# A change to a kernel

A Trainium2 kernel in Tile. Each change is traced through the code before it is run; then its result is given, and at the end why.

## The inputs

From the reference program:

~~~python
kernel_name = 'mk_adj_resnorm_d4_adj_128_351ec7'
~~~

The reference program's inputs, by name, type and shape:

~~~text
x: float32 [4096, 128]
adj: float32 [4096, 4096]
L0_gnn_W: float32 [128, 128]
L0_gnn_a: float32 [256, 1]
L1_gnn_W0: float32 [3, 128, 256]
L1_gnn_b0: float32 [256]
L1_gnn_W1: float32 [3, 256, 128]
L1_gnn_b1: float32 [128]
L2_gnn_weight: float32 [128, 128]
L2_gnn_att_src: float32 [1, 4, 32]
L2_gnn_att_dst: float32 [1, 4, 32]
L2_gnn_bias: float32 [128]
L3_gnn_W_self: float32 [128, 128]
L3_gnn_W_neigh: float32 [128, 128]
~~~

## The kernel

This version passes the check below. Parts that the changes do not touch are left out, as marked.

~~~python
from collections import deque
from contextlib import ExitStack
import numpy as np
import concourse.bass as bass
import concourse.tile as tile
from concourse import mybir
from concourse.masks import make_identity
from concourse._compat import with_exitstack
F32 = mybir.dt.float32
BF16 = mybir.dt.bfloat16
I32 = mybir.dt.int32
AF = mybir.ActivationFunctionType
ALU = mybir.AluOpType
AX = mybir.AxisListType
PSUM = bass.MemoryType.PSUM
P = 128
IB = 512
TB = IB // P
WB = 2 * IB
OWN, OWN4 = 704, 576
LN_EPS = 1e-5
ALPHA = 0.2
E_MAX = 60.0
GAP = 64.0
@with_exitstack
def adj_resnorm_d4(ctx: ExitStack, tc: tile.TileContext, x_in, xT_in, adj, adjT, w0g, w0gT, a0, w1a, b1a,
                   w1b, b1b, w2, w2T, att_src, att_dst, b2, w3s, w3n, out):
    nc = tc.nc
    N, F = x_in.shape
    NT = N // P
    NB = N // IB
    NW = N // WB
    HID = w1a.shape[2]
    HH = HID // P
    H = att_src.shape[1]
    FO = F // H
    const = ctx.enter_context(tc.tile_pool(name="const", bufs=1))
    state = ctx.enter_context(tc.tile_pool(name="state", bufs=1))
    small = ctx.enter_context(tc.tile_pool(name="small", bufs=3))
    def load_const(src, shape, name):
        t = const.tile(shape, F32, name=name)
        nc.scalar.dma_start(t, src)
        return t
    x = state.tile([P, NT, F], F32, name="x")
    xT = state.tile([P, N], F32, name="xT")
# ... lines 46 to 53 left out
    ATS = load_const(att_src.rearrange("o h f -> (h f) o"), [P, 1], "ATS")
    ATD = load_const(att_dst.rearrange("o h f -> (h f) o"), [P, 1], "ATD")
    B2R = load_const(b2.to_broadcast([P, F]), [P, F], "B2R")
    W2S = const.tile([P, F + H], F32, name="W2S")
    nc.scalar.dma_start(W2S[:, 0:F], w2T)
    W3 = const.tile([P, 2, F], F32, name="W3")
    nc.scalar.dma_start(W3[:, 0, :], w3n)
    nc.scalar.dma_start(W3[:, 1, :], w3s)
    ident = const.tile([P, P], F32, name="ident")
    make_identity(nc, ident)
    eps = const.tile([P, 1], F32, name="eps")
    nc.vector.memset(eps, LN_EPS)
    ones = const.tile([P, 1], F32, name="ones")
    nc.vector.memset(ones, 1.0)
    rdeg = const.tile([P, NT], F32, name="rdeg")
    mv = const.tile([P, NT, 2], F32, name="mv")
    es = const.tile([P, NT, H], F32, name="es")
    cs = const.tile([P, NT, H], F32, name="cs")
    deg = const.tile([P, NT, NW + 1], F32, name="deg")
    flag = const.tile([1, 1], I32, name="flag")
    WD = const.tile([P, 96], F32, name="WD")
    selD = const.tile([96, H, P], BF16, name="selD")
    def later_constants(psum, name):
        with tc.tile_pool(name="setup", bufs=1) as pool:
            att = pool.tile([P, 2, H], F32, name="att")
# ... lines 79 to 84 left out
            pw = psum.tile([P, 2, H], F32, name=name)
# ... lines 86 to 89 left out
            rows = pool.tile([96, H], F32, name="rows")
# ... lines 91 to 93 left out
            mean = pool.tile([P, P], F32, name="mean")
            nc.vector.memset(mean, 1.0 / F)
            pw = psum.tile([P, 2 * F], F32, name=name)
            nc.tensor.matmul(pw, mean, W3.rearrange("p s f -> p (s f)"), start=True, stop=True)
            nc.vector.tensor_sub(W3.rearrange("p s f -> p (s f)"), W3.rearrange("p s f -> p (s f)"), pw)
    def chunk(pool, src, ib, c, name="chunk"):
        t = pool.tile([P, TB, IB], F32, name=name)
        nc.sync.dma_start(t, src[ib, c])
        return t
    def transpose4(pool, name, src):
        p = pool.tile([P, TB, P], F32, name=name)
        for k in range(TB):
            nc.tensor.transpose(p[:, k, :], src(k), ident)
        return p
    def stats(r, t):
        st = small.tile([P, 6], F32, name="st")
        nc.vector.bn_stats(st, r)
        nc.vector.bn_aggr(mv[:, t, :], st)
    def normalize(r, ts):
        s = small.tile([P, len(ts)], F32, name="rstd")
        nc.scalar.activation(s, mv[:, ts[0]:ts[-1] + 1, 1], AF.Sqrt, bias=eps)
        nc.vector.reciprocal(s, s)
        for k, t in enumerate(ts):
            nc.vector.tensor_scalar(r[:, k, :], r[:, k, :], mv[:, t, 0:1], s[:, k:k + 1],
                                    op0=ALU.subtract, op1=ALU.mult)
    def normalize_x(g, pool, name):
        normalize(x[:, g * TB:(g + 1) * TB, :], range(g * TB, (g + 1) * TB))
        p = transpose4(pool, name, lambda k: x[:, g * TB + k, :])
        nc.scalar.copy(xT[:, g * IB:(g + 1) * IB], p.rearrange("p k i -> p (k i)"))
    def layer0_general(ps_acc, ps_tr, ps_mm):
        nc.scalar.dma_start(xT, xT_in)
        nc.scalar.dma_start(x, x_in.rearrange("(t p) f -> p t f", p=P))
        with tc.tile_pool(name="g0", bufs=1) as l0:
            hw = state.tile([P, NT, F], F32, name="hw", tag="v")
            ep = l0.tile([P, N], F32, name="ep")
            em = l0.tile([P, N], F32, name="em")
            with tc.tile_pool(name="g0a", bufs=2) as l0a, tc.tile_pool(name="g0ld", bufs=4) as ld:
                u = l0a.tile([P, NT, 2], F32, name="u", bufs=1)
                for g in range(NB):
                    blk = slice(g * IB, (g + 1) * IB)
                    pT = ps_acc.tile([P, IB], F32, name="pacc")
                    nc.tensor.matmul(pT, W0, xT[:, blk], start=True, stop=True)
                    hwT = l0a.tile([P, IB], F32, name="hwT")
                    nc.scalar.copy(hwT, pT)
                    pn = ps_mm.tile([P, TB, F], F32, name="pmm")
# ... lines 139 to 142 left out
                    pu = ps_tr.tile([P, TB, 2], F32, name="ptr")
# ... lines 144 to 146 left out
                up = l0a.tile([P, NT, 2, 3], BF16, name="up", bufs=1)
                un = l0a.tile([P, NT, 2, 3], BF16, name="un", bufs=1)
# ... lines 149 to 154 left out
                sel = l0a.tile([6, 2, P], F32, name="sel", bufs=1)
# ... lines 156 to 158 left out
                for ib in range(NB):
                    pe = ps_acc.tile([6, IB], F32, name="pacc")
                    for c in range(NB):
                        a = chunk(ld, adjT, ib, c)
                        pos = l0a.tile([P, TB, IB], BF16, name="pos")
                        neg = l0a.tile([P, TB, IB], BF16, name="neg")
# ... lines 165 to 172 left out
                    parts = l0a.tile([6, IB], F32, name="parts")
                    nc.scalar.copy(parts, pe)
                    for s, e in ((0, ep), (1, em)):
                        pb = ps_mm.tile([P, IB], F32, name="pmm")
# ... lines 177 to 180 left out
                lo = l0a.tile([P, 2], F32, name="lo", bufs=1)
# ... lines 182 to 186 left out
            with tc.tile_pool(name="g0r", bufs=2) as l0r:
                for t in range(NT):
                    a = l0r.tile([P, N], F32, name="arow")
                    nc.sync.dma_start(a.rearrange("p (w i) -> p w i", w=NW), adj[:, t // 2, :, t % 2, :].rearrange("w p i -> p w i"))
                    s = l0r.tile([P, N], F32, name="s")
                    m = small.tile([P, 1], F32, name="m")
                    mq = small.tile([P, 4], F32, name="mq")
                    nc.vector.scalar_tensor_tensor(s, a, 0.0, ep, op0=ALU.is_gt, op1=ALU.mult)
                    for h in range(4):
                        q = slice(h * N // 4, (h + 1) * N // 4)
                        sn = l0r.tile([P, N // 4], F32, name="sn")
# ... lines 198 to 202 left out
                    z = small.tile([P, 1], F32, name="zr")
# ... lines 204 to 206 left out
                    gT = l0r.tile([P, NT, P], F32, name="gT", bufs=1)
                    po = ps_acc.tile([P, F], F32, name="pacc")
# ... lines 209 to 217 left out
    def layer0(ld, ps_acc, ps_tr, ps_mm):
        with tc.tile_pool(name="l0", bufs=1) as l0, tc.tile_pool(name="l0w", bufs=2) as l0w, \
                tc.tile_pool(name="l0k", bufs=3) as l0k, \
                tc.tile_pool(name="ps_den", bufs=2, space=PSUM) as ps_den:
            hw = state.tile([P, NT, F], F32, name="hw", tag="v")
            numT = state.tile([P, N], F32, name="numT", tag="yn")
            edges = xT
            u = l0.tile([P, NT, 2], F32, name="u")
            both = l0.tile([P, NT, 32], BF16, name="both")
            xp = l0.tile([P, NT, 32], BF16, name="xp")
            e = l0.tile([P, NT], F32, name="e")
            xe = l0.tile([P, NT], F32, name="xe")
            den = l0.tile([P, NT], F32, name="den")
            bad = l0.tile([P, NB * NB + 2], F32, name="bad")
            sel = l0.tile([P, 2], F32, name="sel")
# ... lines 233 to 238 left out
            def split3(dst, col, v):
                for part in range(3):
                    nc.vector.tensor_copy(dst[:, :, col + part], v)
                    if part < 2:
                        nc.vector.tensor_sub(v, v, dst[:, :, col + part])
            WA = l0.tile([P, F + 2], F32, name="WA")
            pw = ps_mm.tile([P, 2], F32, name="pmm")
# ... lines 246 to 248 left out
            for g in range(NB):
                tb = slice(g * TB, (g + 1) * TB)
                for half in range(2):
                    two = slice(g * TB + 2 * half, g * TB + 2 * half + 2)
                    pn = ps_mm.tile([P, 2, F + 2], F32, name="pmm")
# ... lines 254 to 260 left out
            def masks(a):
                pos = l0w.tile([P, TB, IB], BF16, name="pos", bufs=4)
                nc.vector.tensor_scalar(pos, a, 0.0, None, op0=ALU.is_gt)
                return pos
            def edge_sums(pe, pos, j, wgt, first, last):
                for k in range(TB):
                    nc.tensor.matmul(pe[32 * k:32 * k + 32, :], wgt[:, j * TB + k, :], pos[:, k, :],
                                     start=first, stop=last)
            def columns(parts):
                pc = ps_tr.tile([P, TB, 2], F32, name="ptr")
                for k in range(TB):
                    nc.tensor.matmul(pc[:, k, :], parts[:, k * P:(k + 1) * P], sel, start=True, stop=True)
                return pc
            def product(p, j, a, first, last):
                for k in range(TB):
                    nc.tensor.matmul(p, hw[:, j * TB + k, :], a[:, k, :], start=first and k == 0,
                                     stop=last and k == TB - 1)
            def diagonal(i, p, pe, a, pos):
                product(p, i, a, i == 0, True)
                edge_sums(pe, pos, i, xp, True, True)
                nc.scalar.copy(numT[:, i * IB:(i + 1) * IB], p)
                nc.scalar.copy(edges[:, i * IB:(i + 1) * IB], pe)
            def add(i, p, pe):
                for acc, part in ((numT, p), (edges, pe)):
                    blk = acc[:, i * IB:(i + 1) * IB]
                    nc.vector.tensor_add(blk, part, blk)
            def above(i, kept):
                p = ps_acc.tile([P, IB], F32, name="pacc")
                pe = ps_mm.tile([P, IB], F32, name="pmm")
                for n, (j, a) in enumerate(kept):
                    edge_sums(pe, masks(a), j, xp, n == 0, n == len(kept) - 1)
                    product(p, j, a, n == 0, n == len(kept) - 1)
                add(i, p, pe)
            rest = None
            kept = {}
            for i in range(NB):
                tb = slice(i * TB, (i + 1) * TB)
                p = None
                pe = ps_den.tile([P, IB], F32, name="pden")
# ... lines 300 to 302 left out
                for n, j in enumerate(order):
# ... lines 304 to 311 left out
                    junk = l0w.tile([P, TB, IB], BF16, name="junk", bufs=1)
# ... lines 313 to 317 left out
                    if j <= i and p is None and n > 0:
                        p = ps_acc.tile([P, IB], F32, name="pacc")
# ... lines 320 to 326 left out
                parts = l0w.tile([P, IB], F32, name="parts")
# ... lines 328 to 343 left out
            def finish(i):
                tb = slice(i * TB, (i + 1) * TB)
                nc.vector.tensor_add(den[:, tb], columns(edges[:, i * IB:(i + 1) * IB])[:, :, 1], den[:, tb])
                z = small.tile([P, TB], F32, name="z")
                nc.vector.tensor_scalar_max(z, den[:, tb], 1e-27)
                nc.vector.reciprocal(z, z)
                nc.vector.scalar_tensor_tensor(z, den[:, tb], 0.0, z, op0=ALU.is_gt, op1=ALU.mult)
                q = transpose4(ps_tr, "ptr", lambda k: numT[:, (i * TB + k) * P:(i * TB + k + 1) * P])
                for k in range(TB):
                    t = i * TB + k
                    nc.vector.scalar_tensor_tensor(x[:, t, :], q[:, k, :], z[:, k:k + 1], x[:, t, :],
                                                   op0=ALU.mult, op1=ALU.add)
                    stats(x[:, t, :], t)
                normalize_x(i, ps_tr, "ptr")
# ... lines 358 to 361 left out
            for i in range(NB - 3):
                p = None
                for j in range(i + 3, NB):
                    a = chunk(ld, adjT, i, j)
                    if p is None:
                        p = ps_acc.tile([P, IB], F32, name="pacc")
                        pe = ps_den.tile([P, IB], F32, name="pden")
                    edge_sums(pe, masks(a), j, xp, j == i + 3, j == NB - 1)
                    product(p, j, a, j == i + 3, j == NB - 1)
                    if i == 0 and j == i + 3:
                        late.pop(0)()
                        todo += late_done.pop(0)
                    elif todo:
                        finished.append(todo.pop(0))
                        finish(finished[-1])
                add(i, p, pe)
                todo.append(i)
                if late:
                    late.pop(0)()
                    todo += late_done.pop(0)
            for i in todo:
                finish(i)
                finished.append(i)
            total = small.tile([P, 2], F32, name="total")
            nc.vector.tensor_reduce(total[:, 0:1], bad, AX.X, ALU.add)
            nc.vector.tensor_scalar(total[:, 1:2], total[:, 0:1], 0.0, None, op0=ALU.not_equal)
            pb = ps_mm.tile([1, 2], F32, name="pmm")
            nc.tensor.matmul(pb, ones, total, start=True, stop=True)
            nc.vector.tensor_copy(flag, pb[:, 1:2])
        return finished
    def network(usual):
        with ExitStack() as whole:
            enter = lambda **kw: whole.enter_context(tc.tile_pool(reuse_waits="tile", **kw))
            with ExitStack() as first, ExitStack() as l1h_pool:
                ps_acc, ps_tr, ps_mm = [first.enter_context(tc.tile_pool(name=n, bufs=2, space=PSUM, reuse_waits="tile"))
                                        for n in ("ps_acc", "ps_tr", "ps_mm")]
                if not usual:
                    layer0_general(ps_acc, ps_tr, ps_mm)
                    finished = list(range(NB))
# ... lines 401 to 403 left out
                dv = state.tile([96, N], BF16, name="dv")
                l1w = l1h_pool.enter_context(tc.tile_pool(name="l1w", bufs=2, reuse_waits="tile"))
                l1h = l1h_pool.enter_context(tc.tile_pool(name="l1h", bufs=1, reuse_waits="tile"))
                W1A = l1h.tile([P, 3, HID], F32, name="W1A")
                nc.scalar.dma_start(W1A, w1a.rearrange("k p f -> p k f"))
                W1B = l1h.tile([P, 3 * HH, F], F32, name="W1B")
                nc.scalar.dma_start(W1B, w1b.rearrange("k (h p) f -> p (k h) f", p=P))
                def elu(dst, p, bias):
                    r = l1w.tile([P, IB], F32, name="elu_r")
                    n = l1w.tile([P, IB], F32, name="elu_n")
                    nc.scalar.activation(r, p, AF.Relu, bias=bias)
                    nc.vector.tensor_scalar(n, p, bias, 0.0, op0=ALU.add, op1=ALU.min)
                    nc.scalar.activation(n, n, AF.Exp)
                    nc.vector.scalar_tensor_tensor(dst, n, -1.0, r, op0=ALU.add, op1=ALU.add)
                def propagate(stationary, order=range(NB), beside=None):
                    for ib in range(NB):
                        p = ps_acc.tile([P, IB], F32, name="pacc")
                        for n, c in enumerate(order):
                            a = chunk(ld, adjT, ib, c)
                            for k in range(TB):
                                nc.tensor.matmul(p, stationary(c * TB + k), a[:, k, :], start=n == 0 and k == 0,
                                                 stop=n == NB - 1 and k == TB - 1)
                            if beside and n == 0:
                                beside(p, ib)
                        yield ib, slice(ib * IB, (ib + 1) * IB), p
                t1 = state.tile([P, NT, F], F32, name="t1", tag="yn")
                t1T = l1h.tile([P, N], F32, name="t1T")
                hT = l1h.tile([P, HH, N], F32, name="hT")
                wd = l1h.tile([P, HH, F], F32, name="wd")
                nc.vector.tensor_sub(wd, W1B[:, 0:HH, :], W1B[:, 2 * HH:3 * HH, :])
                w2x = l1h.tile([P, HH, F], F32, name="w2x")
                nc.vector.tensor_scalar_mul(w2x, W1B[:, 2 * HH:3 * HH, :], 2.0)
                for ib, blk, p in propagate(lambda jt: x[:, jt, :], finished):
                    nc.scalar.copy(t1T[:, blk], p)
                    q = transpose4(ps_tr, "ptr", lambda k: t1T[:, (ib * TB + k) * P:(ib * TB + k + 1) * P])
                    nc.vector.tensor_copy(t1[:, ib * TB:(ib + 1) * TB, :], q)
                v = state.tile([P, NT, F], F32, name="v")
                for ib, blk, p in propagate(lambda jt: t1[:, jt, :]):
                    t2T = l1w.tile([P, IB], F32, name="t2T")
                    nc.vector.scalar_tensor_tensor(t2T, p, 2.0, xT[:, blk], op0=ALU.mult, op1=ALU.subtract)
                    for hh in range(HH):
                        ph = ps_mm.tile([P, IB], F32, name="pmm")
# ... lines 446 to 448 left out
                    q = ps_tr.tile([P, TB, F], F32, name="ptr")
# ... lines 450 to 454 left out
                w = state.tile([P, NT, F], F32, name="w", tag="yn")
                h0T = xT
                def times_w1(p, ib):
                    for hh in range(HH):
                        nc.tensor.matmul(p, W1B[:, HH + hh, :], hT[:, hh, ib * IB:(ib + 1) * IB], start=False, stop=False)
                for ib, blk, p in propagate(lambda jt: v[:, jt, :], beside=times_w1):
                    lvT = l1w.tile([P, IB], F32, name="t2T")
                    nc.scalar.copy(lvT, p)
                    q = transpose4(ps_tr, "ptr", lambda k: lvT[:, k * P:(k + 1) * P])
                    nc.vector.tensor_copy(w[:, ib * TB:(ib + 1) * TB, :], q)
                    ph = ps_mm.tile([P, IB], F32, name="pmm")
                    for hh in range(HH):
                        nc.tensor.matmul(ph, wd[:, hh, :], hT[:, hh, blk], start=hh == 0, stop=hh == HH - 1)
                    nc.scalar.copy(h0T[:, blk], ph)
            ps_nd = enter(name="ps_nd", bufs=1, space=PSUM)
            ps_a = [enter(name="ps_a", bufs=1, space=PSUM)]
            ps_p = enter(name="ps_p", bufs=1, space=PSUM)
            ps_x = enter(name="ps_x", bufs=1, space=PSUM)
            hc = state.tile([P, NT, H, FO], F32, name="hc", tag="v")
            y = xT.rearrange("p (t f) -> p t f", f=F)
            first_sums = ExitStack()
            ps_first = first_sums.enter_context(tc.tile_pool(name="ps_first", bufs=1, space=PSUM, reuse_waits="tile"))
            l2w = enter(name="l2w", bufs=1)
            def block_end(ib, p):
                blk = slice(ib * IB, (ib + 1) * IB)
                tb = slice(ib * TB, (ib + 1) * TB)
                oT = l2w.tile([P, IB], F32, name="oT", tag="z")
                rn = l2w.tile([P, 2, IB], F32, name="rn", tag="nd")
                r, n = rn[:, 0, :], rn[:, 1, :]
                nc.vector.tensor_add(oT, p, h0T[:, blk])
                nc.vector.tensor_scalar(n, oT, B1B, 0.0, op0=ALU.add, op1=ALU.min)
                nc.scalar.activation(n, n, AF.Exp)
                nc.scalar.activation(r, oT, AF.Relu, bias=B1B)
                nc.vector.scalar_tensor_tensor(oT, n, -1.0, r, op0=ALU.add, op1=ALU.add)
                yield
                q = transpose4(ps_x, "px", lambda k: oT[:, k * P:(k + 1) * P])
                yield
                nc.vector.tensor_add(x[:, tb, :], q, x[:, tb, :])
                for t in range(ib * TB, (ib + 1) * TB):
                    stats(x[:, t, :], t)
                s = small.tile([P, TB], F32, name="rstd")
                m = small.tile([P, TB], F32, name="mean")
                nc.scalar.activation(s, mv[:, tb, 1], AF.Sqrt, bias=eps)
                nc.vector.reciprocal(s, s)
                nc.vector.scalar_tensor_tensor(m, mv[:, tb, 0], -1.0, s, op0=ALU.mult, op1=ALU.mult)
                for k in range(TB):
                    r = x[:, ib * TB + k, :]
                    nc.scalar.activation(r, r, AF.Identity, bias=m[:, k:k + 1], scale=s[:, k:k + 1])
                yield
                q = transpose4(ps_x, "px", lambda k: x[:, ib * TB + k, :])
                yield
                nc.scalar.copy(xT[:, blk], q.rearrange("p k i -> p (k i)"))
                nc.scalar.activation(m[:, 0:1], m[:, 0:1], AF.Exp, scale=0.0)
                nc.gpsimd.tensor_tensor(x[:, tb, :], x[:, tb, :], B2R[:, None, :].to_broadcast([P, TB, F]), ALU.add)
                for half in range(2):
                    two = slice(ib * TB + 2 * half, ib * TB + 2 * half + 2)
                    pn = ps_x.tile([P, 2, F + H], F32, name="px")
                    for k in range(2):
                        t = ib * TB + 2 * half + k
                        nc.tensor.matmul(pn[:, k, :], xT[:, t * P:(t + 1) * P], W2S, start=True, stop=True)
                    yield
                    nc.scalar.activation(cs[:, two, :], pn[:, :, F:F + H], AF.Exp, scale=0.2)
                    nc.scalar.activation(es[:, two, :], pn[:, :, F:F + H], AF.Exp, scale=0.8)
                    for k in range(2):
                        t = ib * TB + 2 * half + k
                        nc.vector.tensor_mul(hc[:, t], pn[:, k, 0:F].rearrange("p (h f) -> p h f", f=FO),
                                             cs[:, t, :][:, :, None].to_broadcast([P, H, FO]))
                ended.append(ib)
            def block_targets(ib):
                blk = slice(ib * IB, (ib + 1) * IB)
                pd = ps_x.tile([96, IB], F32, name="px")
                nc.tensor.matmul(pd, WD, xT[:, blk], start=True, stop=True)
                yield
                nc.scalar.activation(pd, pd, AF.Exp, scale=-0.8)
                nc.scalar.copy(dv[:, blk], pd)
                yield
                nc.vector.tensor_sub(pd, pd, dv[:, blk])
                nc.scalar.copy(dv[32:64, blk], pd[32:64, :])
                nc.scalar.copy(dv[64:96, blk], pd[64:96, :])
                nc.vector.tensor_sub(pd[64:96, :], pd[64:96, :], dv[64:96, blk])
                nc.scalar.copy(dv[64:96, blk], pd[64:96, :])
            def weights(nt, head, den):
                return cs[:, nt, head:head + 1].to_broadcast([P, FO]) if den else hc[:, nt, head, :]
            class Pass:
                def __init__(self, blocks, heads):
                    self.blocks, self.heads = blocks, heads
                    self.parts = [(h, b) for h in heads for b in blocks]
                    self.wide = len(blocks) == 2
                    self.mp, self.half = blocks[0] // 2, blocks[0] % 2
                    self.D, self.made = None, 0
                    self.sums = ps_nd
                def load(self, nt):
                    if self.wide:
                        if nt % 2 == 0:
                            self.a2 = ld.tile([P, 2, WB], F32, name="chunk")
                            nc.sync.dma_start(self.a2, adj[self.mp, nt // 2])
                        a = self.a2[:, nt % 2, :]
                        ap = ps_a[nt % len(ps_a)].tile([P, WB], F32, name="a")
                    else:
                        if nt % 4 == 0:
                            self.a2 = ld.tile([P, 2, WB], F32, name="chunk").rearrange("p r (t i) -> p r t i", t=2)
                            for r in range(2):
                                nc.sync.dma_start(self.a2[:, r], adj[self.mp, nt // 2 + r, :, :, self.half * IB:(self.half + 1) * IB])
                        if nt % 2 == 0:
                            self.ap2 = ps_a[nt // 2 % 2].tile([P, WB], F32, name="a").rearrange("p (t i) -> p t i", t=2)
                            s = self.mp + self.half
                            for k in range(2):
                                nc.scalar.activation(self.ap2[:, k, :], self.a2[:, nt // 2 % 2, k, :], AF.Copy,
                                                     accum_out=deg[:, nt + k, s:s + 1])
                        return self.a2[:, nt // 2 % 2, nt % 2, :], self.ap2[:, nt % 2, :]
                    nc.scalar.activation(ap, a, AF.Copy, accum_out=deg[:, nt, self.mp:self.mp + 1])
                    return a, ap
                def targets(self, parts=range(4)):
                    if self.D is None:
                        self.D = l2w.tile([P, 4, IB], F32, name="D", bufs=2)
                    size = 2 if self in passes[2:4] else 1
                    for some in (parts[i:i + size] for i in range(0, len(parts), size)):
                        ds = []
                        for q, (pool, name) in zip(some, ((ps_x, "px"), (ps_p, "pp"))):
                            head, block = self.parts[q]
                            ds.append(pool.tile([P, IB], F32, name=name))
                            nc.tensor.matmul(ds[-1], selD[:, head, :], dv[:, block * IB:(block + 1) * IB], start=True, stop=True)
                        yield
                        for q, d in zip(some, ds):
                            nc.scalar.copy(self.D[:, q, :], d)
                            self.made += 1
                def step(self, nt, a, ap):
                    assert self.made == 4
                    tau = l2w.tile([P, 4, IB], F32, name="tau", bufs=4)
                    tau2 = l2w.tile([P, 4, IB], F32, name="tau2", bufs=4)
                    n = 2 if self.wide else 1
                    flat = lambda t: t.rearrange("p q i -> p (q i)")
                    for q in range(0, 4, n):
                        head = self.parts[q][0]
                        nc.vector.scalar_tensor_tensor(flat(tau[:, q:q + n]), flat(self.D[:, q:q + n]),
                                                       es[:, nt, head:head + 1], ap, op0=ALU.max, op1=ALU.mult)
                    if self.wide:
                        t, t2 = flat(tau), flat(tau2)
                        nc.vector.tensor_tensor(t2[:, 0:OWN], t[:, 0:OWN], ap[:, 0:OWN], ALU.mult)
                        nc.gpsimd.tensor_tensor(t2[:, OWN:WB], t[:, OWN:WB], a[:, OWN:WB], ALU.mult)
                        nc.gpsimd.tensor_tensor(t2[:, WB:2 * WB], t[:, WB:2 * WB], a, ALU.mult)
                    else:
                        own = OWN4 // 2
                        rep = lambda v, q: v[:, None, :].to_broadcast([P, q, v.shape[1]])
                        nc.vector.tensor_tensor(tau2[:, 0:2, 0:own], tau[:, 0:2, 0:own], rep(ap[:, 0:own], 2), ALU.mult)
                        nc.gpsimd.tensor_tensor(tau2[:, 0:2, own:IB], tau[:, 0:2, own:IB], rep(a[:, own:IB], 2), ALU.mult)
                        nc.gpsimd.tensor_tensor(tau2[:, 2:4, :], tau[:, 2:4, :], rep(a, 2), ALU.mult)
                    return tau, tau2
                def product(self, is_den, nt, r):
                    if nt == 0 and is_den:
                        self.den = self.sums.tile([P, IB], F32, name="den")
                    elif nt == 0:
                        self.num = self.sums.tile([P, IB], F32, name="num")
                    acc = self.den if is_den else self.num
                    for q, (head, _) in enumerate(self.parts):
                        nc.tensor.matmul(acc[32 * q:32 * q + 32, :], weights(nt, head, is_den), r[:, q, :],
                                         start=nt == 0, stop=nt == NT - 1)
                    if nt == NT - 1:
                        if is_den:
                            self.nd = (acc3[:, 0:WB].rearrange("p (q i) -> p q i", q=2) if self is passes[1]
                                       else l2w.tile([P, 2, IB], F32, name="nd"))
                        nc.scalar.copy(self.nd[:, int(is_den), :], acc)
                def finish(self):
                    q = transpose4(ps_x, "px", lambda k: self.nd[:, 1, k * P:(k + 1) * P])
                    yield
                    rd = small.tile([P, TB, 4], F32, name="rd")
                    nc.vector.reciprocal(rd, q.rearrange("p k (g f) -> p k g f", f=FO)[:, :, :, 0])
                    q = transpose4(ps_x, "px", lambda k: self.nd[:, 0, k * P:(k + 1) * P])
                    yield
                    z = l2w.tile([P, TB, 4, FO], F32, name="z")
                    nc.vector.tensor_mul(z.rearrange("p k q f -> p (k q) f"), q.rearrange("p k (g f) -> p (k g) f", f=FO),
                                         rd.rearrange("p k g -> p (k g)")[:, :, None].to_broadcast([P, TB * 4, FO]))
                    n, f = len(self.blocks), slice(self.heads[0] * FO, (self.heads[-1] + 1) * FO)
                    for i, b in enumerate(self.blocks):
                        xb = x[:, b * TB:(b + 1) * TB, f].rearrange("p k (h f) -> p k h f", f=FO)
                        eng = nc.vector if self is passes[-1] else nc.gpsimd
                        eng.tensor_tensor(xb, z.rearrange("p k (h b) f -> p k h b f", b=n)[:, :, :, i, :], xb, ALU.add)
                    yield
            def layer3_blocks(blocks):
                yield
                s = small.tile([P, 2 * TB], F32, name="rstd2")
                for j, b in enumerate(blocks):
                    q = transpose4(ps_x, "px", lambda k: x[:, b * TB + k, :])
                    yield
                    xb = l2w.tile([P, TB, P], F32, name="xb", tag="z")
                    nc.scalar.copy(xb, q)
                    for t in range(b * TB, (b + 1) * TB):
                        stats(x[:, t, :], t)
                    sj = s[:, j * TB:(j + 1) * TB]
                    nc.scalar.activation(sj, mv[:, b * TB:(b + 1) * TB, 1], AF.Sqrt, bias=eps)
                    nc.vector.reciprocal(sj, sj)
                    final = b == NB - 1
                    for half in range(2):
                        q = (ps_nd.tile([P, 2, 2, F], F32, name="den") if final and half else
                             ps_x.tile([P, 2, 2, F], F32, name="px"))
                        for k in range(2):
                            nc.tensor.matmul(q[:, k].rearrange("p s f -> p (s f)"), xb[:, 2 * half + k, :],
                                             W3.rearrange("p s f -> p (s f)"), start=True, stop=True)
                        yield
                        for k in range(2):
                            t = b * TB + 2 * half + k
                            scale = sj[:, 2 * half + k:2 * half + k + 1]
                            nc.scalar.activation(y[:, t, :], q[:, k, 0, :], AF.Copy, scale=scale)
                            if final:
                                nc.vector.tensor_scalar_mul(x[:, t, :], q[:, k, 1, :], scale)
                            else:
                                nc.scalar.activation(x[:, t, :], q[:, k, 1, :], AF.Copy, scale=scale)
            def layer3_product(blocks):
                first, last = blocks[0] == 0, blocks[-1] == NB - 1
                done = None
                for ib in range(NB):
                    parts = 2 if last and ib == NB - 1 else 1
                    n = IB // parts
                    for lo in range(0, IB, n):
                        blk = slice(ib * IB + lo, ib * IB + lo + n)
                        p = (ps_nd.tile([P, n], F32, name="num") if last and (ib + lo // n) % 2 else
                             ps_p.tile([P, n], F32, name="pp"))
                        for c in blocks:
                            if lo == 0:
                                a = chunk(ld, adjT, ib, c)
                            for k in range(TB):
                                end = c == blocks[-1] and k == TB - 1
                                nc.tensor.matmul(p, y[:, c * TB + k, :], a[:, k, lo:lo + n], start=c == blocks[0] and k == 0,
                                                 stop=end)
                                if done and k == 1:
                                    layer3_out(done)
                                    done = None
                                yield end
                        if first:
                            nc.scalar.copy(acc3[:, blk], p)
                        else:
                            nc.vector.tensor_add(acc3[:, blk], p, acc3[:, blk])
                        if last:
                            done = range((ib * IB + lo) // P, (ib * IB + lo + n) // P)
                        yield True
                if done:
                    layer3_out(done)
            def layer3_out(ts):
                q = ps_x.tile([P, len(ts), P], F32, name="px")
                o = l2w.tile([P, len(ts), F], F32, name="o", tag="tau", bufs=4)
                for k, t in enumerate(ts):
                    nc.tensor.transpose(q[:, k, :], acc3[:, t * P:(t + 1) * P], ident)
                for k, t in enumerate(ts):
                    nc.vector.scalar_tensor_tensor(o[:, k, :], q[:, k, :], rdeg[:, t:t + 1], x[:, t, :],
                                                   op0=ALU.mult, op1=ALU.add)
                    stats(o[:, k, :], t)
                s = small.tile([P, len(ts)], F32, name="rstd")
                m = small.tile([P, len(ts)], F32, name="mean")
                nc.scalar.activation(s, mv[:, ts[0]:ts[-1] + 1, 1], AF.Sqrt, bias=eps)
                nc.vector.reciprocal(s, s)
                nc.vector.scalar_tensor_tensor(m, mv[:, ts[0]:ts[-1] + 1, 0], -1.0, s, op0=ALU.mult, op1=ALU.mult)
                final = ts[-1] == NT - 1
                for k in range(len(ts)):
                    if final and k == 0:
                        nc.vector.tensor_scalar(o[:, k, :], o[:, k, :], s[:, k:k + 1], m[:, k:k + 1], op0=ALU.mult, op1=ALU.add)
                    else:
                        nc.scalar.activation(o[:, k, :], o[:, k, :], AF.Identity, bias=m[:, k:k + 1], scale=s[:, k:k + 1])
                dma = nc.sync if final else nc.scalar
                dma.dma_start(out[ts[0] * P:(ts[-1] + 1) * P, :].rearrange("(k p) f -> p k f", p=P), o)
            acc3 = state.tile([P, N], F32, name="acc3", tag="yn")
            with tc.manual_schedule(engines={mybir.EngineType.PE, mybir.EngineType.DVE, mybir.EngineType.Activation,
                                             mybir.EngineType.Pool}):
                chains = deque()
                pieces = deque()
                behind = deque()
                ended = []
                passes = [Pass([2 * mp, 2 * mp + 1], [2 * hp, 2 * hp + 1]) for mp in range(NW - 1) for hp in range(H // 2)]
                passes += [Pass([b], list(range(H))) for b in range(NB - 2, NB)]
                passes[0].sums = ps_first
                todo = deque((p, nt) for nt in range(NT) for p in passes[0:2])
                todo += [(p, nt) for p in passes[2:] for nt in range(NT)]
                ahead = None
                def one(queue):
                    while queue:
                        r = next(queue[0], None)
                        if r is not None or queue[0].gi_frame is not None:
                            return r
                        queue.popleft()
                    return True
                def start_product(blocks):
                    pieces.append(layer3_product(blocks))
                    return
                    yield
                def load():
                    nonlocal ahead
                    if todo and todo[0][0] is not passes[1]:
                        ahead = todo[0][0].load(todo[0][1])
                def step():
                    this, nt = todo.popleft()
                    assert nt // TB in ended
                    tau, tau2 = this.step(nt, *ahead)
                    behind.append((this, nt, tau, tau2))
                    if nt == NT - 1 and this is passes[0]:
                        chains.append(passes[2].targets())
                def num(this, nt, tau2):
                    this.product(False, nt, tau2)
                    if nt == NT - 1 and this is not passes[-1]:
                        if this is passes[0]:
                            first_sums.close()
                            ps_a.append(enter(name="ps_a2", bufs=1, space=PSUM))
                        chains.append(this.finish())
                        if this.heads[-1] == H - 1:
                            chains.append(layer3_blocks(this.blocks))
                            chains.append(start_product(this.blocks))
                        later = passes.index(this) + 2
                        if 2 < later < len(passes):
                            chains.append(passes[later].targets())
                def products():
                    if len(behind) > 2:
                        this, nt, _, tau2 = behind.popleft()
                        num(this, nt, tau2)
                    this, nt, tau, tau2 = behind.popleft()
                    this.product(True, nt, tau)
                    num(this, nt, tau2)
                    this, nt, tau, _ = behind[0]
                    this.product(True, nt, tau)
                for ib in range(NB):
                    early = ib == 1
                    p = ps_nd.tile([P, IB], F32, name="num") if early else ps_p.tile([P, IB], F32, name="pp")
                    cuts = [0, 2, 4, 6, 8] if ib < 4 else [0, 1, 2, 4, 5, 6, 8] if ib < 6 else [0, 2, 4, 5, 6, 8]
                    for first, last in zip(cuts, cuts[1:]):
                        ks = [(c, k) for c in range(first, last) for k in range(TB)]
                        for n, (c, k) in enumerate(ks):
                            if ib > 2 and n in (0, len(ks) // 2):
                                if n == 0:
                                    load()
                                step()
                            if k == 0:
                                a = chunk(ld, adjT, ib, c)
                            nc.tensor.matmul(p, w[:, c * TB + k, :], a[:, k, :], start=c == 0 and k == 0,
                                             stop=c == NB - 1 and k == TB - 1)
                            if n + 1 in (len(ks) // 2, len(ks)) or ib <= 2 and k % 2:
                                one(chains)
                        if last == NB:
                            end = block_end(ib, p)
                            next(end)
                            chains.append(end)
                            chains.append(block_targets(ib))
                            if ib < 2:
                                chains += [this.targets(range(ib, 4, 2)) for this in passes[0:2]]
                        if ib > 2:
                            products()
                load()
                credit = 0.0
                wait = False
                while todo:
                    step()
                    if wait:
                        wait = bool(pieces) and not one(pieces)
                    held = NB - 1 not in ended
                    if not held:
                        load()
                    if todo[0] == (passes[1], NT - 1):
                        while passes[2].made < 4:
                            one(chains)
                    one(chains)
                    if held:
                        load()
                    step()
                    if not pieces:
                        one(chains)
                    load()
                    products()
                    one(chains)
                    credit = min(credit + (2.0 if todo and todo[0][0].wide else 3.4), 6.0) if pieces else 0.0
                    while credit >= 1.0 and pieces and not wait:
                        credit -= 1.0
                        wait = one(pieces)
                this, nt, _, tau2 = behind.popleft()
                num(this, nt, tau2)
                nc.vector.tensor_reduce(rdeg, deg, AX.X, ALU.add)
                nc.vector.tensor_scalar_max(rdeg, rdeg, 1.0)
                nc.vector.reciprocal(rdeg, rdeg)
                for chain in (this.finish(), layer3_blocks(this.blocks)):
                    for _ in chain:
                        one(pieces)
                while pieces:
                    one(pieces)
            for _ in layer3_product(this.blocks):
                pass
    network(True)
    with tc.If(nc.values_load(flag[0:1, 0:1], min_val=0, max_val=P) != 0):
        network(False)
def kernel(x, adj, L0_gnn_W, L0_gnn_a, L1_gnn_W0, L1_gnn_b0, L1_gnn_W1, L1_gnn_b1, L2_gnn_weight,
# ... lines 839 to 841 left out
    x, adj = np.asarray(x), np.asarray(adj)
    def blocks(v, rows, cols):
        return v.reshape(v.shape[0] // rows, rows // P, P, v.shape[1] // cols, cols).transpose(3, 0, 2, 1, 4)
    column_blocks = lambda v: np.asarray(v).reshape(-1, P).T
    host = {
        "x": x, "xT": x.T, "adj": blocks(adj, 2 * P, 2 * IB), "adjT": blocks(adj.T, IB, IB),
        "w0g": L0_gnn_W, "w0gT": np.asarray(L0_gnn_W).T, "a0": column_blocks(L0_gnn_a),
        "w1a": L1_gnn_W0, "b1a": column_blocks(L1_gnn_b0), "w1b": L1_gnn_W1, "b1b": column_blocks(L1_gnn_b1),
        "w2": L2_gnn_weight, "w2T": np.asarray(L2_gnn_weight).T, "att_src": L2_gnn_att_src,
        "att_dst": L2_gnn_att_dst, "b2": np.asarray(L2_gnn_bias)[None, :], "w3s": L3_gnn_W_self, "w3n": L3_gnn_W_neigh,
    }
    nc = bacc.Bacc("TRN2", target_bir_lowering=False, num_devices=1)
    arrays, args = {}, []
    for name, value in host.items():
        v = np.ascontiguousarray(value)
        arrays[f"in_{name}"] = v
        args.append(nc.dram_tensor(f"in_{name}", v.shape, mybir.dt.from_np(v.dtype), kind="ExternalInput").ap())
    args.append(nc.dram_tensor("out_0", x.shape, mybir.dt.from_np(x.dtype), kind="ExternalOutput").ap())
# ... lines 860 to 864 left out
~~~

## The check

Each version is built for the chip and then run in the instruction-level simulator with its race detector on. The run must end, and the outputs must be finite and agree with the reference within bounds. A version can fail by a data race, a semaphore race, a deadlock, NaN or inf, wrong values, a read of memory that it has not written, or a refusal by the build. The simulator fills memory that was never written with NaN and refuses most reads of bytes that still belong to an earlier tile. Tile gives a tile its slot at its first write; tiles of one tag take their slots in the order in which the code first writes them, while other ready work may be reordered; a deadlock over slots is found when the kernel is built. The race detector takes semaphore waits and drains, with what follows from them, as order. Queue order serves between TensorE's matmuls and transposes, except in the row-tile case below; on another engine it does not order a compute instruction's write after an earlier compute instruction's read, whatever the distance. It also counts as data races, when nothing orders them, two engines on one PSUM bank and 32-partition quadrant, reads included; two matmuls from different row tiles of one tiling mode into one bank and quadrant; and two Pool instructions in which different Q7 cores both read or both write the same 16 partitions, the cores being counted from each operand's start partition. A wait on an engine's compute instruction covers its earlier compute instructions. Most reads of SBUF or PSUM bytes last written under another tensor's name are refused, padding included.

## Change 1, to the kernel above

~~~diff
--- before.py
+++ after.py
@@ -567,7 +567,7 @@
                 def targets(self, parts=range(4)):
                     if self.D is None:
                         self.D = l2w.tile([P, 4, IB], F32, name="D", bufs=2)
-                    size = 2 if self in passes[2:4] else 1
+                    size = 2 if self is passes[2] else 1
                     for some in (parts[i:i + size] for i in range(0, len(parts), size)):
                         ds = []
                         for q, (pool, name) in zip(some, ((ps_x, "px"), (ps_p, "pp"))):
@@ -590,7 +590,8 @@
                                                        es[:, nt, head:head + 1], ap, op0=ALU.max, op1=ALU.mult)
                     if self.wide:
                         t, t2 = flat(tau), flat(tau2)
-                        nc.vector.tensor_tensor(t2[:, 0:OWN], t[:, 0:OWN], ap[:, 0:OWN], ALU.mult)
+                        only = self is passes[1] and NB - 1 in ended
+                        nc.vector.tensor_tensor(t2[:, 0:OWN], t[:, 0:OWN], (a if only else ap)[:, 0:OWN], ALU.mult)
                         nc.gpsimd.tensor_tensor(t2[:, OWN:WB], t[:, OWN:WB], a[:, OWN:WB], ALU.mult)
                         nc.gpsimd.tensor_tensor(t2[:, WB:2 * WB], t[:, WB:2 * WB], a, ALU.mult)
                     else:
@@ -615,14 +616,19 @@
                                        else l2w.tile([P, 2, IB], F32, name="nd"))
                         nc.scalar.copy(self.nd[:, int(is_den), :], acc)
                 def finish(self):
-                    q = transpose4(ps_x, "px", lambda k: self.nd[:, 1, k * P:(k + 1) * P])
+                    more = (ps_p, "pp") if self in passes[0:2] else (ps_nd, "den") if self is passes[-1] else None
+                    turn = lambda pool, name, i: transpose4(pool, name, lambda k: self.nd[:, i, k * P:(k + 1) * P])
+                    q = turn(ps_x, "px", 1)
+                    if more:
+                        qn = turn(*more, 0)
                     yield
                     rd = small.tile([P, TB, 4], F32, name="rd")
                     nc.vector.reciprocal(rd, q.rearrange("p k (g f) -> p k g f", f=FO)[:, :, :, 0])
-                    q = transpose4(ps_x, "px", lambda k: self.nd[:, 0, k * P:(k + 1) * P])
-                    yield
+                    if not more:
+                        qn = turn(ps_x, "px", 0)
+                        yield
                     z = l2w.tile([P, TB, 4, FO], F32, name="z")
-                    nc.vector.tensor_mul(z.rearrange("p k q f -> p (k q) f"), q.rearrange("p k (g f) -> p (k g) f", f=FO),
+                    nc.vector.tensor_mul(z.rearrange("p k q f -> p (k q) f"), qn.rearrange("p k (g f) -> p (k g) f", f=FO),
                                          rd.rearrange("p k g -> p (k g)")[:, :, None].to_broadcast([P, TB * 4, FO]))
                     n, f = len(self.blocks), slice(self.heads[0] * FO, (self.heads[-1] + 1) * FO)
                     for i, b in enumerate(self.blocks):
@@ -644,14 +650,18 @@
                     nc.scalar.activation(sj, mv[:, b * TB:(b + 1) * TB, 1], AF.Sqrt, bias=eps)
                     nc.vector.reciprocal(sj, sj)
                     final = b == NB - 1
+                    qs = []
                     for half in range(2):
-                        q = (ps_nd.tile([P, 2, 2, F], F32, name="den") if final and half else
-                             ps_x.tile([P, 2, 2, F], F32, name="px"))
+                        pool, name = ((ps_nd, "den") if final else (ps_p, "pp") if blocks[0] == 0 else (ps_x, "px"))
+                        q = (pool if half else ps_x).tile([P, 2, 2, F], F32, name=name if half else "px")
                         for k in range(2):
                             nc.tensor.matmul(q[:, k].rearrange("p s f -> p (s f)"), xb[:, 2 * half + k, :],
                                              W3.rearrange("p s f -> p (s f)"), start=True, stop=True)
+                        qs.append((half, q))
+                        if half == 0 and (final or blocks[0] == 0):
+                            continue
                         yield
-                        for k in range(2):
+                        for half, q, k in [(half, q, k) for half, q in qs for k in range(2)]:
                             t = b * TB + 2 * half + k
                             scale = sj[:, 2 * half + k:2 * half + k + 1]
                             nc.scalar.activation(y[:, t, :], q[:, k, 0, :], AF.Copy, scale=scale)
@@ -659,6 +669,7 @@
                                 nc.vector.tensor_scalar_mul(x[:, t, :], q[:, k, 1, :], scale)
                             else:
                                 nc.scalar.activation(x[:, t, :], q[:, k, 1, :], AF.Copy, scale=scale)
+                        qs.clear()
             def layer3_product(blocks):
                 first, last = blocks[0] == 0, blocks[-1] == NB - 1
                 done = None
@@ -756,6 +767,8 @@
                         if this.heads[-1] == H - 1:
                             chains.append(layer3_blocks(this.blocks))
                             chains.append(start_product(this.blocks))
+                            if this is passes[1]:
+                                chains.append(block_targets(NB - 1))
                         later = passes.index(this) + 2
                         if 2 < later < len(passes):
                             chains.append(passes[later].targets())
@@ -789,7 +802,8 @@
                             end = block_end(ib, p)
                             next(end)
                             chains.append(end)
-                            chains.append(block_targets(ib))
+                            if ib < NB - 1:
+                                chains.append(block_targets(ib))
                             if ib < 2:
                                 chains += [this.targets(range(ib, 4, 2)) for this in passes[0:2]]
                         if ib > 2:
~~~

### Trace

1. The diff, hunk by hunk.
 - `targets`: pairing (ps_x "px" plus ps_p "pp") is kept for `passes[2]` only; `passes[3]` makes its four D parts one at a time in "px".
 - `step`: the DVE product of `passes[1]` reads `a` (SBUF chunk) in place of `ap` (PSUM) once block 7 has ended.
 - `finish`: for passes 0 and 1 the numerator transposes go to "pp", for the last pass to ps_nd "den", both before the first yield.
 - `layer3_blocks`: the second half goes to "pp" for blocks [0,1] and to "den" for block 7; there both halves are issued before one yield.
 - `num`: `block_targets(NB - 1)` is appended after `start_product` of `passes[1]`.
 - The block loop no longer appends `block_targets(7)`.

2. Sizes. The cuts run to 8, so NB = 8, N = 4096, NT = 32, NW = 4. `att_src` has four heads of 32 columns, so H = 4. Passes 0 to 5 are wide, 6 and 7 hold blocks [6] and [7]. PSUM: ps_nd 2 banks, ps_a 2, ps_p 1, ps_x 1, ps_first 2, later replaced by ps_a2 with 2. That is 8. The new tiles, [P,4,128] and [P,2,2,128] in fp32, are 2 KiB each and use existing names, so no bank is added.

3. Does the `a` operand outlive its slot? `ahead` holds `(a, ap)` from the `load()` before pass 0's step; `load` returns early while `todo[0]` is `passes[1]`. Both steps of one nt therefore use the same pair. Pool already reads `a` in the same step through `a[:, OWN:WB]`, so the chunk's lifetime gains no later point in the code, only one more reader. Values match, since `ap` is an `AF.Copy` of `a` in fp32. Both operands start at partition 0, so the quadrant hazard that the Trainium skill describes for VectorE's two SBUF inputs does not arise. DVE writes columns 0:704 of `tau2`, Pool the rest. The scalar_tensor_tensor before it still reads `ap`.

4. When does the chain for passes 0 and 1 run? Steps within the block loop: 8 for ib 3, 12 each for 4 and 5, 10 each for 6 and 7, which is 52, so nt 0 to 25 are done. Six iterations of `while todo` cover nt 26 to 31. The assertion `nt // TB in ended` wants block 7 at nt 28; `block_end(7)` keeps its place in `chains`, as only the entry after it has gone.

5. At pass 0's step nt 31, `passes[2].targets()` is appended, and the loop `while passes[2].made < 4` drives it to completion, so it cannot spin on an empty queue. Then `products()` runs num of (p1,30), den and num of (p0,31), which appends `finish`, then den of (p1,31). The num of (p1,31) comes one iteration later and appends finish(1), layer3_blocks([0,1]), start_product, block_targets(7), targets(3).

6. Is "pp" free when finish(0) takes it? With bufs=1 and a manual PE order, a second writer placed before the earlier tile's last matmul would be a slot cycle. Users of "pp": the block loop's `p`, read in `next(end)` at once; targets(2), whose copies are all written in the code before step 5's `products()`; and layer3_product. `pieces` is empty until start_product, so no product holds the bank. `one` advances only `queue[0]`, so chain generators never interleave. finish(0)'s `tensor_mul` of `qn` is traced before finish(1) begins. No cycle here.

7. Is `nd[:, 0]` written before the early transposes? `product(False, 31, ...)` ends with `nc.scalar.copy(self.nd[:, int(is_den), :], acc)`, and `chains.append(this.finish())` follows that call. For pass 1, `nd` is a view of `acc3`; the first write to it by layer3_product comes later, after the chain has traced both transposes. For the last pass, `num(this, nt, tau2)` stands above the loop over `this.finish()`. All three have their data.

8. layer3_blocks([0,1]). b = 0: transposes into "px", yield, the copy to `xb`; half 0 into "px", `continue`; half 1 into "pp"; yield; then the list gives (0,q,0),(0,q,1),(1,q,0),(1,q,1). The inner loop rebinds `half`, but the outer iterator is unaffected, and `t` and `scale` use the rebound value correctly. `qs.clear()` empties the list. b = 1 repeats. For blocks such as [2,3] each half is issued and consumed alone, as before, in "px". The last "pp" reader is traced before start_product appends the piece.

9. Block 7 in the tail: finish(7) puts `qn` in "den", whose former owner `passes[7].den` was copied out in `product`. layer3_blocks([7]) reuses "den" after the `tensor_mul`. Pieces live then are of block [6], where `last` is false, so they use "pp" only, and layer3_out takes no "px". ACT and DVE both read the banks of `q`; the Trainium skill warns of collisions between different engines on a bank and quadrant, and here the tile dependencies that serialize same-bank pairs of engines keep them ordered.

10. Delayed block_targets(7): it reads `xT` columns of block 7. `y` aliases `xT`, and layer3_blocks([0,1]) writes only columns of blocks 0 and 1; columns of block 7 are overwritten by layer3_blocks([7]), at the end. It writes `dv` block 7, which only `passes[7].targets` reads, appended after pass 5. Its `pd` is in "px" and is not reused before its last read, as the chain is sequential.

11. targets(3) now runs with a layer3_product possibly holding "pp" across yields. A pair would take "pp" in the middle of an accumulation; does it? No: `size` is 1 for `passes[3]`, and zip with one q takes only `(ps_x, "px")`. Its D takes the slot of `passes[1].D`, whose last step is past.

12. Does `made` reach 4 before pass 3 starts? Calls needed: finish(0) 2, finish(1) 2, layer3_blocks 5, block_targets 2, targets(3) 4 plus an ending one, about 16. Pass 2 has 16 iterations with at least two `one(chains)` each, three while `pieces` is empty, so about 30 or more. The assertion holds. The chains that passes 2 to 6 append have the same lengths as before, and finish(6), layer3_blocks([6]) and start_product fit in pass 7's iterations.

13. Lines left out in `load_const`'s neighbours, `layer0` and `kernel` do not touch the changed names. Weighing: no fault was found. The riskiest access is the use of single-buffered "pp" in finish(0), finish(1) and layer3_blocks([0,1]); `pieces.append(layer3_product(blocks))`, reached only after them in the same chain, closes it, with `size = 2 if self is passes[2] else 1` for pass 3. The forecast is that the version passes.

Verdict before the run: it passes the check (chance of passing: 88 in 100).

### Result

The version passed the check.

## Why change 1 passed

A near version deadlocked:

~~~text
DeadlockException: Deadlock detected!
Tile pp_5965 (needed by I-5966, InstMatmult from kernel.py::576) is waiting for a slot of tag 'pp' (without tag= or offset=, a tile's tag is its name) of pool 'ps_p' (bufs=1); all of that tag's slots are held by pp_5943.
Tile chunk_6099 (needed by I-6100, InstDMACopy from kernel.py::550) is waiting for a slot of tag 'chunk' (without tag= or offset=, a tile's tag is its name) of pool 'ld' (bufs=5); all of that tag's slots are held by chunk_5944, chunk_5974, chunk_6020, chunk_6040, chunk_6060.
If the tiles on a line above must be live at the same time, raise bufs= for their tag or give some of them another tag.
[cut]
~~~

From that version to this one:

~~~diff
--- before.py
+++ after.py
@@ -568,5 +568,5 @@
                     if self.D is None:
                         self.D = l2w.tile([P, 4, IB], F32, name="D", bufs=2)
-                    size = 2 if self in passes[2:4] else 1
+                    size = 2 if self is passes[2] else 1
                     for some in (parts[i:i + size] for i in range(0, len(parts), size)):
                         ds = []
~~~

The risky place is `targets` of `passes[3]`. The change puts `block_targets(NB - 1)` between `start_product` and that chain, so two yields let pieces run first. `layer3_product` then holds the only "pp" slot until `nc.scalar.copy(acc3[:, blk], p)`, which needs its last matmul on PE. A D part placed in "pp" at that point stands before the remaining matmuls in PE's fixed order and waits for a slot that is freed only after them.

`size = 2 if self is passes[2] else 1` prevents it: `zip` with one part takes only `(ps_x, "px")`. The near version differs in this line alone. Its message has pp_5965 waiting on pp_5943, held in `ps_p` (bufs=1); these are likely the second D part of a `passes[3]` pair and the product's `p`.

The starting kernel had the pair too. There `start_product` ends without yielding, and `one` goes straight into `targets`. Counted through, this falls on the first `one(chains)` of an iteration; the call after `products()` issues the second pair, and only then do pieces start. The deciding rule, that a tile waits until its slot is free, is in the message; the cycle follows from the code order. The pass shows nothing about a chip.

The trace in hindsight. The forecast was right. Step 11 decided it: it asked whether a pair "would take "pp" in the middle of an accumulation" and closed that with `size` 1 for `passes[3]`, which is what the near version lacked. The 52 steps before the `while todo` loop, the 16 chain calls and the 16 iterations of pass 2 recount correctly. The trace did not say why the pair was safe in the starting kernel. The result settles for the build and simulator the doubts on early `qn` in "pp" and "den", the joint halves in `layer3_blocks`, the `a` operand and the late `dv` block. No finding rested on left-out lines.

To carry over. When a chain is inserted between the one that starts an interleaved accumulation and one that borrows the same single-buffered PSUM tag, count the yields to see whether the borrower's matmul now falls inside the accumulation in PE's order.
